# A change to a kernel

A Trainium2 kernel in raw Bass. Each change is traced through the code before it is run; then its result is given, and at the end why.

## The inputs

From the reference program:

~~~python
kernel_name = 'mk_lm_tower_d1_tok_ids256_r4_1782e4'
~~~

The reference program's inputs, by name, type and shape:

~~~text
x: int32 [64, 200]
L0_tok_item_emb: float32 [50001, 64]
L0_tok_pos_emb: float32 [200, 64]
L0_tok_ln0_w: float32 [64]
L0_tok_ln0_b: float32 [64]
L0_tok_cw: float32 [2, 101, 64, 2]
L0_tok_fln_w: float32 [2, 64]
L0_tok_fln_b: float32 [2, 64]
L0_tok_d1_w: float32 [2, 64, 256]
L0_tok_d1_b: float32 [2, 256]
L0_tok_d2_w: float32 [2, 256, 64]
L0_tok_d2_b: float32 [2, 64]
L0_tok_iln_w: float32 [2, 64]
L0_tok_iln_b: float32 [2, 64]
L0_attn_Wq: float32 [64, 512]
L0_attn_Wk: float32 [64, 512]
L0_attn_Wv: float32 [64, 512]
L0_attn_Wo: float32 [512, 64]
L0_ffn_Wr: float32 [64, 8]
L0_ffn_br: float32 [8]
L0_ffn_ln_g: float32 [8, 64]
L0_ffn_ln_b: float32 [8, 64]
L0_ffn_W1: float32 [8, 64, 256]
L0_ffn_b1: float32 [8, 256]
L0_ffn_W2: float32 [8, 256, 64]
L0_ffn_b2: float32 [8, 64]
~~~

## The kernel

This version passes the check below. Parts that the changes do not touch are left out, as marked.

~~~python
from contextlib import ExitStack
import concourse.bass as bass
from concourse import mybir
F32 = mybir.dt.float32
F16 = mybir.dt.float16
I32 = mybir.dt.int32
ALU = mybir.AluOpType
ACT = mybir.ActivationFunctionType
AX_X = mybir.AxisListType.X
RMAX = bass.bass_isa.ReduceOp.max
BATCH = 64
SEQ = 200
HID = 64
DFF = 256
HEADS = 8
EXPERTS = 8
EDIM = 256
LAYERS = 2
P = 128
S = SEQ // 2
TILES = 2 * BATCH
GT = 8
GROUPS = TILES // GT
# ... lines 24 to 29 stand in the diff
CSTEPS = HID // CH
EPS_TOK = 1e-12
EPS_LN = 1e-5
ds = bass.ds
# ... lines 34 to 38 left out
def first(g):
    return isinstance(g, int) and g == 0
# ... lines 41 to 61 left out
def build(nc, x, emb, pos, ln0_w, ln0_b, cw, fln_w, fln_b, d1_w, d1_b, d2_w, d2_b, iln_w, iln_b,
          wq, wk, wv, wo, wr, br, ln_g, ln_b, w1, b1, w2, b2, dft_re, dft_im, eye, selector, iota8,
          kern_dram, out):
    ctx = ExitStack()
    names = {}
    def sem(name):
        if name not in names:
            names[name] = ctx.enter_context(nc.semaphore(name))
        return names[name]
    def sb(stack, name, shape, dt=F32):
# ... lines 72 to 77 stand in the diff
        NHALF, PHALF = sb(ctx, "NHALF", [P, GT]), sb(ctx, "PHALF", [P, GT])
        EPS_T, EPS_L = sb(ctx, "EPS_T", [P, GT]), sb(ctx, "EPS_L", [P, GT])
        D1Z = sb(ctx, "D1Z", [P, LAYERS, 2, DFF])
# ... lines 81 to 92 stand in the diff
        W2S = sb(ctx, "W2S", [P, EXPERTS, 2, HID])
        B1S = sb(ctx, "B1S", [P, EXPERTS, 2])
        B2S = sb(ctx, "B2S", [P, EXPERTS])
        BR = sb(ctx, "BR", [S, EXPERTS])
        SEL = sb(ctx, "SEL", [P, EXPERTS, HID], F16)
        IOTA = sb(ctx, "IOTA", [S, EXPERTS])
        MX = sb(ctx, "MX", [P, 4])
        SC = sb(ctx, "SC", [P, 4])
        with ExitStack() as st:
# ... lines 102 to 107 left out
            GB = sb(st, "GB", [S, LAYERS, HID])
            CW0 = sb(st, "CW0", [S, LAYERS, HID, 2])
            KERN = sb(st, "KERN", [HID, LAYERS, LAGS])
            WX = sb(st, "WX", [HID, 3, HEADS * HID])
            WXT = sb(st, "WXT", [HID, 3, HEADS, 2, HID])
            WO = sb(st, "WO", [HID, HEADS, HID])
            AN = sb(st, "AN", [P, HEADS, HID])
            BN = sb(st, "BN", [P, HEADS, HID])
# ... lines 116 to 118 left out
            LB = sb(st, "LB", [HID, EXPERTS])
            WRN = sb(st, "WRN", [P, EXPERTS])
            MXP = sb(st, "MXP", [P, 4])
            INV = sb(st, "INV", [P, 4])
# ... lines 123 to 131 left out
            SS, RS, RT = (sb(st, f"n_{n}", [S, GT]) for n in ("SS", "RS", "RT"))
# ... lines 133 to 211 left out
            def _(pe):
# ... lines 213 to 228 left out
                for e in range(EXPERTS):
                    for c in range(2):
                        last = nc.tensor.matmul(B1P[:, e, c:c + 1], W1R[:, e, c * P:(c + 1) * P], LB[:, e:e + 1],
                                                start=True, stop=True)
                last.then_inc(sem("b1_done"), 1)
            @block.vector
# ... lines 235 to 258 stand in the diff
                nc.vector.tensor_copy(BN[:], BP_[:]).then_inc(sem("ab_copied"), 1)
                dve.wait_ge(sem("ab_copied"), 2)
                dve.wait_ge(sem("w1_scaled"), 1)
                flat = [AN[:].rearrange("p h d -> p (h d)"), BN[:].rearrange("p h d -> p (h d)"),
                        W1N[:].rearrange("p h d -> p (h d)"), WRN[:]]
# ... lines 264 to 287 stand in the diff
                    xv = xg.rearrange("s (b u) h -> s b u h", u=2)
                    nc.vector.tensor_tensor(xv, xv, POS[:].unsqueeze(1).broadcast_to([S, GT // 2, 2, HID]),
                                            ALU.add).then_inc(sem("pos_added"), 1)
# ... lines 291 to 295 left out
                def scale(g, b):
                    dve.wait_ge(sem("n_sq"), g + 1)
                    count = [NEWTON * g]
                    def link(ins):
                        ins.then_inc(sem("n_newton"), 1)
                        count[0] += 1
                        dve.wait_ge(sem("n_newton"), count[0])
# ... lines 303 to 305 left out
                    link(v.tensor_scalar(RS[:].bitcast(I32), SS[:].bitcast(I32), -0.5, float(0x5F3759DF), ALU.mult, ALU.add))
                    for _ in range(4):
                        link(v.tensor_tensor(RT[:], RS[:], RS[:], ALU.mult))
# ... lines 309 to 323 stand in the diff
                    YP = [pb(st, f"YP{l}_{i}", [S, CH, TILES]) for i in range(NT)]
                    block = st.enter_context(nc.Block())
# ... lines 326 to 361 left out
                with ExitStack() as st:
                    def two(name, shape, dt=F32):
                        return [sb(st, f"{name}{l}_{i}", shape, dt) for i in range(2)]
# ... lines 365 to 371 left out
                    PT = pb(st, f"f_PT{l}", [P, 512])
                    PH = [pb(st, f"f_PH{l}_{i}", [P, 512]) for i in range(4)]
                    PY = [pb(st, f"f_PY{l}_{i}", [P, 512]) for i in range(2)]
                    PR = pb(st, f"f_PR{l}", [S, GT, HID])
# ... lines 376 to 381 stand in the diff
                            nc.vector.reduce_sum(SUM[b][:, k, :], src, AX_X).then_inc(sem(f"f_sum{k}"), 1)
# ... lines 383 to 386 left out
                        def squares(k, g, b):
                            dve.wait_ge(sem(f"f_sq{k}"), gb + g + 1)
                            nc.vector.reduce_sum(SS[b][:, k, :], SQ[b][:, k], AX_X).then_inc(sem(f"f_ss{k}"), 1)
                        def scale(k, g, b, out_):
                            dve.wait_ge(sem(f"f_rs{k}"), gb + g + 1)
                            nc.vector.tensor_tensor(out_, CEN[b][:, k], RS[b][:, k, :].unsqueeze(2).broadcast_to([S, GT, HID]),
                                                    ALU.mult).then_inc(sem(f"f_norm{k}"), 1)
# ... lines 394 to 407 left out
                        def scale_out(g, b):
# ... lines 409 to 412 left out
                            scale(1, g, b, HB[b][:])
                            dve.wait_ge(sem("f_norm1"), gb + g + 1)
                            nc.vector.tensor_tensor(HB[b][:], HB[b][:], LASTW[:].unsqueeze(1).broadcast_to([S, GT, HID]),
# ... lines 416 to 423 stand in the diff
                    @block.scalar
                    def _(act):
                        def square(k, g, b):
                            act.wait_ge(sem(f"f_cen{k}"), gb + g + 1)
                            nc.scalar.activation(SQ[b][:, k], CEN[b][:, k], ACT.Square, scale=HID ** -0.5).then_inc(sem(f"f_sq{k}"), 1)
# ... lines 429 to 434 left out
                        def gelu(g, b):
                            if late(g):
                                act.wait_ge(sem("f_y"), gb + g - 1)
                            for i in range(4):
                                par, c = divmod(i, 2)
# ... lines 440 to 446 stand in the diff
                        def rstd(k, g, b):
                            pool.wait_ge(sem(f"f_ss{k}"), gb + g + 1)
                            nc.gpsimd.tensor_tensor(RS[b][:, k, :], SS[b][:, k, :], EPS_T[0:S, :], ALU.add).then_inc(sem(f"f_var{k}"), 1)
# ... lines 450 to 456 stand in the diff
                            pe.wait_ge(sem("f_norm0"), gb + g + 1)
                            if not first(g):
# ... lines 459 to 480 left out
                        def transpose_out(g, b):
                            pe.wait_ge(sem("f_r"), gb + g + 1)
                            if not first(g):
                                pe.wait_ge(sem("f_cen1"), gb + g)
                            for p in range(GT // 2):
# ... lines 486 to 492 stand in the diff
            SUM, SS, RS = two("a_SUM", [S, PT_]), two("a_SS", [S, PT_]), two("a_RS", [S, PT_])
# ... lines 494 to 504 stand in the diff
            block = st.enter_context(nc.Block())
            def exists(p):
# ... lines 507 to 512 stand in the diff
                    nc.vector.reduce_sum(SUM[b][:], tiles_of(p), AX_X).then_inc(sem("a_sum"), 1)
                    dve.wait_ge(sem("a_sum"), p + 1)
                    nc.vector.scalar_tensor_tensor(CEN[b][:], SUM[b][:].unsqueeze(2).broadcast_to([S, PT_, HID]),
                                                   -1.0 / HID, tiles_of(p), ALU.mult, ALU.add).then_inc(sem("a_cen"), 1)
                def squares(p, b):
                    dve.wait_ge(sem("a_sq"), p + 1)
                    nc.vector.reduce_sum(SS[b][:], SQ[b][:], AX_X).then_inc(sem("a_ss"), 1)
                def scale(p, b):
# ... lines 521 to 523 left out
                    nc.vector.tensor_tensor(XN[b][:], CEN[b][:].unsqueeze(2).broadcast_to([S, PT_, 2, HID]),
# ... lines 525 to 574 stand in the diff
                def rstd(p, b):
                    pool.wait_ge(sem("a_ss"), p + 1)
# ... lines 577 to 583 stand in the diff
                    act.wait_ge(sem("a_cen"), p + 1)
# ... lines 585 to 631 stand in the diff
                    last.then_inc(sem("a_xt"), 1)
                def values(p, b, i):
                    pe.wait_ge(sem("a_l2"), p + 1)
                    if not (isinstance(p, int) and p == 0 and i == 0):
                        pe.wait_ge(sem("a_u_sb"), p * PT_ + i)
# ... lines 637 to 661 stand in the diff
                                                    AT[h % 2][:, bb, jc * SEQ:(jc + 1) * SEQ],
                                                    start=(h == 0 and jc == 0), stop=(h == HEADS - 1 and jc == 1))
                    last.then_inc(sem("a_av"), 1)
                def transpose_out(p, b):
                    pe.wait_ge(sem("a_relu"), p + 1)
# ... lines 667 to 705 stand in the diff
            SUM, SS, RS, RV, VR = (two(f"m_{n}", [S, GT]) for n in ("SUM", "SS", "RS", "RV", "VR"))
            CEN, SQ, XN = two("m_CEN", [S, GT, HID]), two("m_SQ", [S, GT, HID]), two("m_XN", [S, GT, 2, HID])
            H2, L2 = two("m_H2", [P, 2, NC], F16), two("m_L2", [P, 2, NC], F16)
            LOG, EQ, OH1, OH2 = (sb(st, f"m_{n}", [S, GT, EXPERTS]) for n in ("LOG", "EQ", "OH1", "OH2"))
# ... lines 710 to 715 left out
            WT = two("m_WT", [P, 2, NC], F16)
# ... lines 717 to 719 left out
            ACC = two("m_ACC", [P, NC])
# ... lines 721 to 725 left out
            PY = pb(st, "m_PY", [P, 512])
            PW = pb(st, "m_PW", [P, 512])
# ... lines 728 to 730 left out
            def exists(g):
                return not isinstance(g, int) or 0 <= g < GROUPS
            @block.sync
            def _(sp):
                for g in range(GROUPS):
                    sp.wait_ge(sem("m_out"), g + 1)
# ... lines 737 to 743 stand in the diff
                nc.vector.memset(ZERO[:], 0.0).then_inc(sem("m_init"), 1)
                nc.vector.memset(ETILE[:], 2.718281828459045).then_inc(sem("m_init"), 1)
                nc.vector.tensor_copy(EYE16[:], EYE[0:S, 0:S]).then_inc(sem("m_init"), 1)
# ... lines 747 to 749 left out
                def centre(g, b):
                    nc.vector.reduce_sum(SUM[b][:], tiles_of(g), AX_X).then_inc(sem("m_sum"), 1)
                    dve.wait_ge(sem("m_sum"), g + 1)
                    nc.vector.scalar_tensor_tensor(CEN[b][:], SUM[b][:].unsqueeze(2).broadcast_to([S, GT, HID]),
                                                   -1.0 / HID, tiles_of(g), ALU.mult, ALU.add).then_inc(sem("m_cen"), 1)
                def squares(g, b):
                    dve.wait_ge(sem("m_sq"), g + 1)
                    nc.vector.reduce_sum(SS[b][:], SQ[b][:], AX_X).then_inc(sem("m_ss"), 1)
                def scale(g, b):
                    dve.wait_ge(sem("m_rs"), g + 1)
                    nc.vector.tensor_tensor(XN[b][:], CEN[b][:].unsqueeze(2).broadcast_to([S, GT, 2, HID]),
                                            RS[b][:].unsqueeze(2).unsqueeze(3).broadcast_to([S, GT, 2, HID]),
                                            ALU.mult).then_inc(sem("m_norm"), 1)
# ... lines 763 to 767 left out
                def route(g, b, part):
                    step = [NR * g + (0, 7, 13)[part]]
                    def link(ins):
                        ins.then_inc(sem("m_route"), 1)
                        step[0] = step[0] + 1
                        dve.wait_ge(sem("m_route"), step[0])
                    def bc(t):
                        return t[:].unsqueeze(2).broadcast_to([S, GT, EXPERTS])
# ... lines 776 to 788 left out
                    elif part == 1:
# ... lines 790 to 795 left out
                        v.tensor_tensor(DF[:], M2[:], M1[:], ALU.subtract).then_inc(sem("m_diff"), 1)
                    else:
                        dve.wait_ge(sem("m_exp"), g + 1)
# ... lines 799 to 813 stand in the diff
                    dve.wait_ge(sem("m_w"), n + 1)
                    nc.vector.tensor_copy(WBS[e % 2][:], PW[:, 0:NC]).then_inc(sem("m_wbs"), 1)
# ... lines 816 to 870 left out
                    def link(ins):
                        ins.then_inc(sem("m_stat"), 1)
                        step[0] = step[0] + 1
                        pool.wait_ge(sem("m_stat"), step[0])
# ... lines 875 to 882 left out
                    def link(ins):
                        ins.then_inc(sem("m_stat2"), 1)
                        step[0] = step[0] + 1
                        pool.wait_ge(sem("m_stat2"), step[0])
# ... lines 887 to 926 left out
                def square(g, b):
                    act.wait_ge(sem("m_cen"), g + 1)
                    nc.scalar.activation(SQ[b][:], CEN[b][:], ACT.Square, scale=HID ** -0.5).then_inc(sem("m_sq"), 1)
                def high(g, b):
                    act.wait_ge(sem("m_xt"), g + 1)
                    for i in range(2):
                        nc.scalar.copy(H2[b][:, i, :], PT[i][:, 0:NC]).then_inc(sem("m_h2"), 1)
# ... lines 934 to 1062 left out
    consts = {
        "dft_re": (fold * _np.cos(angle)).astype(_np.float32),
        "dft_im": (-fold * _np.sin(angle)).astype(_np.float32),
        "eye": _np.eye(P, dtype=_np.float32),
        "selector": sel,
        "iota8": (_np.arange(EXPERTS) - EXPERTS).astype(_np.float32),
# ... lines 1069 to 1079 left out
~~~

## The check

Each version is built for the chip and then run in the instruction-level simulator with its race detector on. The run must end, and the outputs must be finite and agree with the reference within bounds. A version can fail by a data race, a semaphore race, a deadlock, NaN or inf, wrong values, a read of memory that it has not written, or a refusal by the build. The simulator fills memory that was never written with NaN and refuses most reads of bytes that still belong to an earlier tile. The race detector takes semaphore waits and drains, with what follows from them, as order. Queue order serves between TensorE's matmuls and transposes, except in the row-tile case below; on another engine it does not order a compute instruction's write after an earlier compute instruction's read, whatever the distance. It also counts as data races, when nothing orders them, two engines on one PSUM bank and 32-partition quadrant, reads included; two matmuls from different row tiles of one tiling mode into one bank and quadrant; and two Pool instructions in which different Q7 cores both read or both write the same 16 partitions, the cores being counted from each operand's start partition. A wait on an engine's compute instruction covers its earlier compute instructions. Most reads of SBUF or PSUM bytes last written under another tensor's name are refused, padding included.

## Change 1, to the kernel above

~~~diff
--- before.py
+++ after.py
@@ -24,6 +24,7 @@
 NC = GT // 2 * S
 PT_ = 4
 PAIRS = BATCH // 2
+AHEAD = 2
 NBIN = SEQ // 2 + 1
 LAGS = SEQ + S
 CH = 4
@@ -72,6 +73,7 @@
         return stack.enter_context(nc.sbuf_tensor(name, shape, dt))
     def pb(stack, name, shape, dt=F32):
         return stack.enter_context(nc.psum_tensor(name, shape, dt))
+    zs = ExitStack()
     with ctx:
         X = sb(ctx, "X", [P, TILES, HID])
         EYE = sb(ctx, "EYE", [P, P])
@@ -81,12 +83,13 @@
         D2 = sb(ctx, "D2", [P, LAYERS, 2, HID])
         D1B = sb(ctx, "D1B", [P, LAYERS, 2])
         D2B = sb(ctx, "D2B", [P, LAYERS])
+        BSUM = sb(ctx, "BSUM", [P, HID])
         FW = sb(ctx, "FW", [P, LAYERS])
         FB = sb(ctx, "FB", [P, LAYERS])
         LASTW = sb(ctx, "LASTW", [S, HID])
         LASTB = sb(ctx, "LASTB", [S, HID])
         CBIAS = sb(ctx, "CBIAS", [S, LAYERS, HID])
-        AS = sb(ctx, "AS", [P, HEADS, P], F16)
+        AS = sb(ctx, "AS", [P, HEADS, HID], F16)
         BS = sb(ctx, "BS", [P, HEADS, HID], F16)
         W1S = sb(ctx, "W1S", [P, EXPERTS, EDIM], F16)
         WRS = sb(ctx, "WRS", [P, EXPERTS], F16)
@@ -235,24 +238,25 @@
             def _(dve):
                 nc.vector.memset(D1Z[:], 0.0).then_inc(sem("cleared"), 1)
                 for tile, value in ((NHALF, -0.5), (PHALF, 0.5), (EPS_T, EPS_TOK), (EPS_L, EPS_LN)):
-                    nc.vector.memset(tile[:], value).then_inc(sem("consts"), 1)
+                    nc.vector.memset(tile[:], value)
                 dve.wait_ge(sem("small_loads"), n_small)
+                count = [0]
+                def link(ins):
+                    ins.then_inc(sem("prepared"), 1)
+                    count[0] += 1
+                    dve.wait_ge(sem("prepared"), count[0])
                 for l in range(LAYERS):
                     dve.wait_ge(sem("kernel_summed"), l + 1)
-                    nc.vector.tensor_copy(KERN[:, l, :], KP[:, l, 0:LAGS]).then_inc(sem("k_a"), 1)
-                    dve.wait_ge(sem("k_a"), l + 1)
-                    nc.vector.tensor_scalar(KERN[:, l, S - 1:S], KERN[:, l, S - 1:S], 1.0, None,
-                                            ALU.add).then_inc(sem("k_b"), 1)
-                    dve.wait_ge(sem("k_b"), l + 1)
+                    link(nc.vector.tensor_copy(KERN[:, l, :], KP[:, l, 0:LAGS]))
+                    link(nc.vector.tensor_scalar(KERN[:, l, S - 1:S], KERN[:, l, S - 1:S], 1.0, None, ALU.add))
                     nc.vector.tensor_scalar(KERN[:, l, :], KERN[:, l, :], GAIN[:, l:l + 1], None,
                                             ALU.mult).then_inc(sem("kernel_ready"), 1)
-                    nc.vector.tensor_scalar(CBIAS[:, l, :], CW0[:, l, :, 0], 1.0, None, ALU.add).then_inc(sem("cb_a"), 1)
-                    dve.wait_ge(sem("cb_a"), l + 1)
-                    nc.vector.tensor_tensor(CBIAS[:, l, :], CBIAS[:, l, :], GB[:, l, :], ALU.mult).then_inc(sem("cb_b"), 1)
+                    link(nc.vector.tensor_scalar(CBIAS[:, l, :], CW0[:, l, :, 0], 1.0, None, ALU.add))
+                    nc.vector.tensor_tensor(CBIAS[:, l, :], CBIAS[:, l, :], GB[:, l, :], ALU.mult)
                 nc.vector.tensor_tensor(W1N[:], W1N[:], LG[:].unsqueeze(2).broadcast_to([P, EXPERTS, EDIM]),
                                         ALU.mult).then_inc(sem("w1_scaled"), 1)
                 dve.wait_ge(sem("b1_done"), 1)
-                nc.vector.tensor_tensor(B1S[:], B1S[:], B1P[:], ALU.add).then_inc(sem("b1_ready"), 1)
+                nc.vector.tensor_tensor(B1S[:], B1S[:], B1P[:], ALU.add)
                 dve.wait_ge(sem("a_done"), 1)
                 nc.vector.tensor_copy(AN[:], AP_[:]).then_inc(sem("ab_copied"), 1)
                 dve.wait_ge(sem("b_done"), 1)
@@ -264,24 +268,19 @@
                 for i, w in enumerate(flat):
                     nc.vector.reduce_max(MXP[:, i:i + 1], w, AX_X, apply_absolute_value=True).then_inc(sem("maxima"), 1)
                 dve.wait_ge(sem("max_all"), 1)
-                nc.vector.tensor_scalar(MX[:], MX[:], 1e-30, None, ALU.max).then_inc(sem("mx_guard"), 1)
-                dve.wait_ge(sem("mx_guard"), 1)
-                nc.vector.reciprocal(INV[:], MX[:]).then_inc(sem("mx_inv"), 1)
-                nc.vector.tensor_copy(SC[:], MX[:]).then_inc(sem("sc_a"), 1)
-                dve.wait_ge(sem("sc_a"), 1)
-                nc.vector.tensor_scalar(SC[:, 0:1], SC[:, 0:1], float(HID) ** 0.5, None, ALU.mult).then_inc(sem("sc_b"), 1)
-                dve.wait_ge(sem("mx_inv"), 1)
-                dst = [AS[:, :, 0:HID], BS[:], W1S[:], WRS[:]]
+                link(nc.vector.tensor_scalar(MX[:], MX[:], 1e-30, None, ALU.max))
+                nc.vector.tensor_copy(SC[:, 2:4], MX[:, 2:4])
+                nc.vector.tensor_scalar(SC[:, 0:1], MX[:, 0:1], 0.5 * float(HID) ** 0.5, None, ALU.mult)
+                nc.vector.tensor_scalar(SC[:, 1:2], MX[:, 1:2], 0.5, None, ALU.mult)
+                link(nc.vector.reciprocal(INV[:], MX[:]))
+                dst = [AS[:], BS[:], W1S[:], WRS[:]]
                 src = [AN[:], BN[:], W1N[:], WRN[:]]
                 for i in range(4):
-                    nc.vector.tensor_scalar(src[i], src[i], INV[:, i:i + 1], None, ALU.mult).then_inc(sem("normed"), 1)
-                    dve.wait_ge(sem("normed"), i + 1)
-                    nc.vector.tensor_copy(dst[i], src[i]).then_inc(sem("high"), 1)
-                    dve.wait_ge(sem("high"), i + 1)
-                    nc.vector.tensor_tensor(dst[i][HID:], src[i][HID:], dst[i][HID:], ALU.subtract).then_inc(sem("low"), 1)
-                dve.wait_ge(sem("low"), 4)
-                nc.vector.tensor_copy(AS[:, :, HID:], AS[:, :, 0:HID]).then_inc(sem("a_twice"), 1)
-                dve.wait_ge(sem("a_twice"), 1)
+                    link(nc.vector.tensor_scalar(src[i], src[i], INV[:, i:i + 1], None, ALU.mult))
+                    link(nc.vector.tensor_copy(dst[i], src[i]))
+                    nc.vector.tensor_tensor(dst[i][HID:], src[i][HID:], dst[i][HID:], ALU.subtract)
+                link(nc.vector.reduce_sum(BSUM[:], BN[:].rearrange("p h d -> p d h"), AX_X))
+                nc.vector.tensor_scalar(BSUM[:], BSUM[:], 0.5, None, ALU.mult)
                 def centre(g, b):
                     dve.wait_ge(sem(f"gathered{g}"), 16 * GT)
                     xg = X[0:S, g * GT:(g + 1) * GT, :]
@@ -309,15 +308,15 @@
                         link(v.scalar_tensor_tensor(RT[:], RT[:], -0.5, SS[:], ALU.mult, ALU.mult))
                         link(v.scalar_tensor_tensor(RS[:], RT[:], 1.5, RS[:], ALU.add, ALU.mult))
                     v.tensor_tensor(X[0:S, g * GT:(g + 1) * GT, :], CEN[b][:],
-                                    RS[:].unsqueeze(2).broadcast_to([S, GT, HID]), ALU.mult).then_inc(sem("n_out"), 1)
+                                    RS[:].unsqueeze(2).broadcast_to([S, GT, HID]), ALU.mult)
                 for g in range(GROUPS + 1):
                     if g < GROUPS:
                         centre(g, g % 2)
                     if g > 0:
                         scale(g - 1, (g - 1) % 2)
+        Z = sb(zs, "Z", [P, TILES, HID])
         for l in range(LAYERS):
             with ExitStack() as lay:
-                Z = sb(lay, f"Z{l}", [P, TILES, HID])
                 with ExitStack() as st:
                     NT = 4
                     T = [sb(st, f"T{l}_{i}", [S, CH, SEQ]) for i in range(NT)]
@@ -376,6 +375,7 @@
                     block = st.enter_context(nc.Block())
                     gb = l * GROUPS
                     last_layer = l == LAYERS - 1
+                    count = AHEAD if last_layer else GROUPS
                     @block.vector
                     def _(dve):
                         def centre(k, src, g, b):
@@ -416,8 +416,8 @@
                                                     ALU.mult).then_inc(sem("f_lastw"), 1)
                             dve.wait_ge(sem("f_lastw"), g + 1)
                             nc.vector.tensor_tensor(xg, HB[b][:], LASTB[:].unsqueeze(1).broadcast_to([S, GT, HID]),
-                                                    ALU.add).then_inc(sem("f_lastb"), 1)
-                        pipelined(dve, GROUPS, 2, [
+                                                    ALU.add)
+                        pipelined(dve, count, 2, [
                             (lambda g, b: centre(0, Z[0:S, ds(g * GT, GT), :], g, b), 0), (scale_in, 1), (residual, 2),
                             (lambda g, b: squares(0, g, b), 0), (centre_out, 2), (scale_out, 3),
                             (lambda g, b: squares(1, g, b), 2)])
@@ -440,7 +440,7 @@
                                 act.wait_ge(sem("f_h"), 4 * (gb + g) + i + 1)
                                 nc.scalar.activation(G[b][:, par, c, :], PH[i][:, 0:NC], ACT.Gelu,
                                                      bias=D1B[:, l, c:c + 1]).then_inc(sem("f_gelu"), 1)
-                        pipelined(act, GROUPS, 2, [(lambda g, b: square(0, g, b), 0), (affine, 1),
+                        pipelined(act, count, 2, [(lambda g, b: square(0, g, b), 0), (affine, 1),
                                                    (gelu, 1), (lambda g, b: square(1, g, b), 2)])
                     @block.gpsimd
                     def _(pool):
@@ -450,7 +450,7 @@
                             pool.wait_ge(sem(f"f_var{k}"), gb + g + 1)
                             nc.gpsimd.tensor_tensor(RS[b][:, k, :], RS[b][:, k, :], NHALF[0:S, 0:GT],
                                                     ALU.pow).then_inc(sem(f"f_rs{k}"), 1)
-                        pipelined(pool, GROUPS, 2, [(lambda g, b: rstd(0, g, b), 0), (lambda g, b: rstd(1, g, b), 2)])
+                        pipelined(pool, count, 2, [(lambda g, b: rstd(0, g, b), 0), (lambda g, b: rstd(1, g, b), 2)])
                     @block.tensor
                     def _(pe):
                         def transpose_in(g, b):
@@ -486,7 +486,7 @@
                                 last = nc.tensor.transpose(PR[:, 2 * p:2 * p + 2, :], R[b][:, p * S:(p + 1) * S],
                                                            EYE[:])
                             last.then_inc(sem("f_rt"), 1)
-                        pipelined(pe, GROUPS, 2, [(transpose_in, 1), (transpose_out, 2), (up, 1), (down, 1)])
+                        pipelined(pe, count, 2, [(transpose_in, 1), (transpose_out, 2), (up, 1), (down, 1)])
         with ExitStack() as st:
             def two(name, shape, dt=F32):
                 return [sb(st, f"{name}_{i}", shape, dt) for i in range(2)]
@@ -494,11 +494,21 @@
             CEN, SQ, XN = two("a_CEN", [S, PT_, HID]), two("a_SQ", [S, PT_, HID]), two("a_XN", [S, PT_, 2, HID])
             H2, L2 = two("a_H2", [P, NC], F16), two("a_L2", [P, NC], F16)
             U = two("a_U", [S, PT_, HEADS, HID])
-            TS = two("a_TS", [P, NC], F16)
+            TS = two("a_TS", [P, 2, NC], F16)
             AT = two("a_AT", [S, 2, NC])
             RO = two("a_RO", [P, SEQ])
-            PT = pb(st, "a_PT", [P, 512])
+            XS = two("a_XS", [P, 2])
+            CB = two("a_CB", [P, 1])
             PU = pb(st, "a_PU", [P, 512])
+            PT = PU
+            fSUM, fSS, fRS = (sb(st, f"x_{n}", [S, 2, GT]) for n in ("SUM", "SS", "RS"))
+            fCEN, fSQ = (sb(st, f"x_{n}", [S, 2, GT, HID]) for n in ("CEN", "SQ"))
+            fXN, fHB = (sb(st, f"x_{n}", [S, GT, HID]) for n in ("XN", "HB"))
+            fXT, fR = (sb(st, f"x_{n}", [P, NC]) for n in ("XT", "R"))
+            fG = sb(st, "x_G", [P, 4, NC])
+            PF = pb(st, "x_PF", [P, 512])
+            PFR = PF[0:S, :].rearrange("s (t h) -> s t h", h=HID)
+            L1 = LAYERS - 1
             PTT = pb(st, "a_PTT", [P, 512])
             PO = pb(st, "a_PO", [P, 512])
             PS = [pb(st, f"a_PS{i}", [P, 2, 512]) for i in range(2)]
@@ -507,6 +517,15 @@
                 return not isinstance(p, int) or 0 <= p < PAIRS
             def tiles_of(p):
                 return X[0:S, ds(p * PT_, PT_), :]
+            def grouped(eng, begin, main):
+                begin()
+                main(0)
+                with eng.Fori(1, GROUPS - AHEAD) as g:
+                    main(g)
+                for g in range(GROUPS - AHEAD, GROUPS):
+                    main(g)
+            def fed(g):
+                return not isinstance(g, int) or g + AHEAD < GROUPS
             @block.vector
             def _(dve):
                 def centre(p, b):
@@ -525,50 +544,98 @@
                                             RS[b][:].unsqueeze(2).unsqueeze(3).broadcast_to([S, PT_, 2, HID]),
                                             ALU.mult).then_inc(sem("a_norm"), 1)
                 def low(p, b):
-                    dve.wait_ge(sem("a_h2"), p + 1)
+                    dve.wait_ge(sem("a_h2"), 2 * p + 2)
                     nc.vector.tensor_tensor(L2[b][:], PT[:, 0:NC], H2[b][:], ALU.subtract).then_inc(sem("a_l2"), 1)
                 def values(p, b, i):
                     dve.wait_ge(sem("a_u"), p * PT_ + i + 1)
                     nc.vector.tensor_copy(U[b][:, i, :, :].rearrange("s h d -> s (h d)"),
                                           PU[0:S, :]).then_inc(sem("a_u_sb"), 1)
-                def query_low(n, k):
+                def query_low(n, h):
+                    own, other = slice((h % 2) * HID, (h % 2 + 1) * HID), slice((1 - h % 2) * HID, (2 - h % 2) * HID)
+                    ts = TS[h // 2 % 2]
                     dve.wait_ge(sem("a_tcast"), n + 1)
-                    nc.vector.tensor_tensor(TS[k][HID:, :], PTT[HID:, 0:NC], TS[k][HID:, :],
+                    nc.vector.tensor_tensor(ts[other, h % 2, :], PTT[own, 0:NC], ts[own, h % 2, :],
                                             ALU.subtract).then_inc(sem("a_tlow"), 1)
+                def feed_forward(g, k):
+                    v = nc.vector
+                    zg = Z[0:S, ds((g + AHEAD) * GT, GT), :]
+                    xg = X[0:S, ds((g + AHEAD) * GT, GT), :]
+                    def wide(t):
+                        return t.unsqueeze(2).broadcast_to([S, GT, HID])
+                    if k in (0, 10):
+                        i = k // 10
+                        src = (zg, PFR)[i]
+                        if i:
+                            dve.wait_ge(sem("x_rt"), g + 1)
+                        v.reduce_sum(fSUM[:, i, :], src, AX_X).then_inc(sem(f"x_sum{i}"), 1)
+                        dve.wait_ge(sem(f"x_sum{i}"), g + 1)
+                        v.scalar_tensor_tensor(fCEN[:, i], wide(fSUM[:, i, :]), -1.0 / HID, src, ALU.mult,
+                                               ALU.add).then_inc(sem(f"x_cen{i}"), 1)
+                    if k in (1, 11):
+                        i = k // 10
+                        dve.wait_ge(sem(f"x_sq{i}"), g + 1)
+                        v.reduce_sum(fSS[:, i, :], fSQ[:, i], AX_X).then_inc(sem(f"x_ss{i}"), 1)
+                    if k in (3, 13):
+                        i = k // 10
+                        dve.wait_ge(sem(f"x_rs{i}"), g + 1)
+                        v.tensor_tensor((fXN, fHB)[i][:], fCEN[:, i], wide(fRS[:, i, :]), ALU.mult).then_inc(sem(f"x_norm{i}"), 1)
+                    if k == 9:
+                        dve.wait_ge(sem("x_y"), g + 1)
+                        v.scalar_tensor_tensor(fR[:], PF[:, 0:NC], D2B[:, L1:L1 + 1], fXT[:], ALU.add,
+                                               ALU.add).then_inc(sem("x_r"), 1)
+                    if k == 14:
+                        dve.wait_ge(sem("x_norm1"), g + 1)
+                        v.tensor_tensor(fHB[:], fHB[:], LASTW[:].unsqueeze(1).broadcast_to([S, GT, HID]),
+                                        ALU.mult).then_inc(sem("x_w"), 1)
+                    if k == 15:
+                        dve.wait_ge(sem("x_w"), g + 1)
+                        v.tensor_tensor(xg, fHB[:], LASTB[:].unsqueeze(1).broadcast_to([S, GT, HID]),
+                                        ALU.add).then_inc(sem("x_b"), 1)
+                def constant(p, b):
+                    dve.wait_ge(sem("a_c"), p + 1)
+                    nc.vector.tensor_scalar(CB[b][:], PU[:, 2 * P:2 * P + 1], SC[:, 1:2], None, ALU.mult).then_inc(sem("a_cb"), 1)
                 def add(p):
                     dve.wait_ge(sem("a_ot"), p + 1)
                     xv = tiles_of(p).rearrange("s (b u) d -> s u b d", u=2)
                     nc.vector.tensor_tensor(xv, xv, PU[0:S, 0:2 * P].rearrange("s (u b d) -> s u b d", u=2, b=2),
                                             ALU.add).then_inc(sem("a_added"), 1)
-                def begin(p, b):
-                    if first(p):
-                        centre(0, 0)
-                        squares(0, 0)
-                        scale(0, 0)
-                        low(0, 0)
-                        for i in range(PT_):
-                            values(0, 0, i)
-                        query_low(0, 0)
-                def main(p, b):
-                    nxt, nb = p + 1, 1 - b
-                    for h in range(HEADS):
-                        n = p * HEADS + h
-                        if h < HEADS - 1 or exists(nxt):
-                            query_low(n + 1, (h + 1) % 2)
-                        if h == 2 and exists(p - 1):
-                            add(p - 1)
-                        if exists(nxt):
-                            if h == 0:
-                                centre(nxt, nb)
-                            if h == 1:
-                                squares(nxt, nb)
+                def begin():
+                    centre(0, 0)
+                    squares(0, 0)
+                    scale(0, 0)
+                    low(0, 0)
+                    for i in range(PT_):
+                        values(0, 0, i)
+                    query_low(0, 0)
+                    query_low(1, 1)
+                def main(g):
+                    for b in range(2):
+                        p = 2 * g + b
+                        nxt, nb = p + 1, 1 - b
+                        for h in range(HEADS):
+                            n = p * HEADS + h
+                            if h < HEADS - 2 or exists(nxt):
+                                query_low(n + 2, (h + 2) % HEADS)
                             if h == 2:
-                                scale(nxt, nb)
-                            if h == 4:
-                                low(nxt, nb)
-                            if h >= 4:
-                                values(nxt, nb, h - 4)
-                pipelined(dve, PAIRS, 2, [(begin, 0), (main, 1)])
+                                constant(p, b)
+                            if h == 2 and exists(p - 1):
+                                add(p - 1)
+                            if exists(nxt):
+                                if h == 0:
+                                    if b and not first(g):
+                                        dve.wait_ge(sem("x_b"), g)
+                                    centre(nxt, nb)
+                                if h == 1:
+                                    squares(nxt, nb)
+                                if h == 2:
+                                    scale(nxt, nb)
+                                if h == 4:
+                                    low(nxt, nb)
+                                if h >= 4:
+                                    values(nxt, nb, h - 4)
+                            if fed(g):
+                                feed_forward(g, b * HEADS + h)
+                grouped(dve, begin, main)
                 add(PAIRS - 1)
             @block.gpsimd
             def _(pool):
@@ -577,7 +644,18 @@
                     nc.gpsimd.tensor_tensor(RS[b][:], SS[b][:], EPS_L[0:S, 0:PT_], ALU.add).then_inc(sem("a_var"), 1)
                     pool.wait_ge(sem("a_var"), p + 1)
                     nc.gpsimd.tensor_tensor(RS[b][:], RS[b][:], NHALF[0:S, 0:PT_], ALU.pow).then_inc(sem("a_rs"), 1)
-                pipelined(pool, PAIRS, 2, [(rstd, 0)])
+                def feed_forward(g, i):
+                    pool.wait_ge(sem(f"x_ss{i}"), g + 1)
+                    nc.gpsimd.tensor_tensor(fRS[:, i, :], fSS[:, i, :], EPS_T[0:S, :], ALU.add).then_inc(sem(f"x_var{i}"), 1)
+                    pool.wait_ge(sem(f"x_var{i}"), g + 1)
+                    nc.gpsimd.tensor_tensor(fRS[:, i, :], fRS[:, i, :], NHALF[0:S, :], ALU.pow).then_inc(sem(f"x_rs{i}"), 1)
+                def main(g):
+                    for b in range(2):
+                        if exists(2 * g + b + 1):
+                            rstd(2 * g + b + 1, 1 - b)
+                        if fed(g):
+                            feed_forward(g, b)
+                grouped(pool, lambda: rstd(0, 0), main)
             @block.scalar
             def _(act):
                 def square(p, b):
@@ -585,47 +663,73 @@
                     nc.scalar.activation(SQ[b][:], CEN[b][:], ACT.Square, scale=HID ** -0.5).then_inc(sem("a_sq"), 1)
                 def high(p, b):
                     act.wait_ge(sem("a_xt"), p + 1)
-                    nc.scalar.copy(H2[b][:], PT[:, 0:NC]).then_inc(sem("a_h2"), 1)
-                def query_high(n, k):
-                    act.wait_ge(sem("a_t"), n + 1)
-                    nc.scalar.copy(TS[k][:], PTT[:, 0:NC]).then_inc(sem("a_tcast"), 1)
-                def sigmoid(n, k):
+                    for bb in range(2):
+                        cols = slice(bb * SEQ, (bb + 1) * SEQ)
+                        nc.scalar.activation(H2[b][:, cols], PT[:, cols], ACT.Identity,
+                                             accum_out=XS[b][:, bb:bb + 1]).then_inc(sem("a_h2"), 1)
+                def query_high(pair, h):
+                    own = slice((h % 2) * HID, (h % 2 + 1) * HID)
+                    act.wait_ge(sem("a_t"), pair + 1)
+                    nc.scalar.copy(TS[h // 2 % 2][own, h % 2, :], PTT[own, 0:NC]).then_inc(sem("a_tcast"), 1)
+                def feed_forward(g, k):
+                    if k in (0, 10):
+                        i = k // 10
+                        act.wait_ge(sem(f"x_cen{i}"), g + 1)
+                        nc.scalar.activation(fSQ[:, i], fCEN[:, i], ACT.Square, scale=HID ** -0.5).then_inc(sem(f"x_sq{i}"), 1)
+                    if k == 4:
+                        act.wait_ge(sem("x_xt"), g + 1)
+                        nc.scalar.activation(fXT[:], PF[:, 0:NC], ACT.Identity, bias=FB[:, L1:L1 + 1],
+                                             scale=FW[:, L1:L1 + 1]).then_inc(sem("x_xt_sb"), 1)
+                    if 5 <= k <= 8:
+                        i = k - 5
+                        act.wait_ge(sem("x_h"), 4 * g + i + 1)
+                        nc.scalar.activation(fG[:, i, :], PF[:, 0:NC], ACT.Gelu,
+                                             bias=D1B[:, L1, i % 2:i % 2 + 1]).then_inc(sem("x_g"), 1)
+                def tanh(n, k):
                     act.wait_ge(sem("a_s"), n + 1)
                     if late(n):
                         act.wait_ge(sem("a_av"), n - 1)
-                    nc.scalar.activation(AT[k][:], PS[k][0:S, :, 0:NC], ACT.Sigmoid,
-                                         scale=SC[0:S, 0:1]).then_inc(sem("a_sig"), 1)
+                    nc.scalar.activation(AT[k][:], PS[k][0:S, :, 0:NC], ACT.Tanh,
+                                         scale=SC[0:S, 0:1]).then_inc(sem("a_tanh"), 1)
                 def relu(p, b):
                     act.wait_ge(sem("a_av"), (p + 1) * HEADS)
                     if late(p):
                         act.wait_ge(sem("a_ot"), p - 1)
-                    nc.scalar.activation(RO[b][:], PO[:, 0:SEQ], ACT.Relu, scale=SC[:, 1:2]).then_inc(sem("a_relu"), 1)
-                def begin(p, b):
-                    if first(p):
-                        square(0, 0)
-                        high(0, 0)
-                        query_high(0, 0)
-                def main(p, b):
-                    nxt, nb = p + 1, 1 - b
-                    for h in range(HEADS):
-                        n = p * HEADS + h
-                        if h < HEADS - 1 or exists(nxt):
-                            query_high(n + 1, (h + 1) % 2)
-                        if h == 4 and exists(nxt):
-                            high(nxt, nb)
-                        sigmoid(n, h % 2)
-                        if h == 0 and exists(p - 1):
-                            relu(p - 1, nb)
-                        if exists(nxt) and h == 0:
-                            square(nxt, nb)
-                pipelined(act, PAIRS, 2, [(begin, 0), (main, 1)])
+                    act.wait_ge(sem("a_cb"), p + 1)
+                    nc.scalar.activation(RO[b][:], PO[:, 0:SEQ], ACT.Relu, bias=CB[b][:], scale=SC[:, 1:2]).then_inc(sem("a_relu"), 1)
+                def begin():
+                    square(0, 0)
+                    high(0, 0)
+                    query_high(0, 0)
+                    query_high(0, 1)
+                def main(g):
+                    for b in range(2):
+                        p = 2 * g + b
+                        nxt, nb = p + 1, 1 - b
+                        for h in range(HEADS):
+                            n = p * HEADS + h
+                            k = b * HEADS + h
+                            if h < HEADS - 2 or exists(nxt):
+                                query_high(p * (HEADS // 2) + h // 2 + 1, (h + 2) % HEADS)
+                            if h == 4 and exists(nxt):
+                                high(nxt, nb)
+                            if fed(g) and 4 <= k <= 8:
+                                feed_forward(g, k)
+                            tanh(n, h % 2)
+                            if h == 0 and exists(p - 1):
+                                relu(p - 1, nb)
+                            if h == 0 and exists(nxt):
+                                square(nxt, nb)
+                            if fed(g) and k in (0, 10):
+                                feed_forward(g, k)
+                grouped(act, begin, main)
                 relu(PAIRS - 1, (PAIRS - 1) % 2)
             @block.tensor
             def _(pe):
                 def transpose_in(p, b):
                     pe.wait_ge(sem("a_norm"), p + 1)
                     if not first(p):
-                        pe.wait_ge(sem("a_l2"), p)
+                        pe.wait_ge(sem("a_u_sb"), p * PT_)
                     for i in range(PT_):
                         last = nc.tensor.transpose(PT[:, i * S:(i + 1) * S],
                                                    XN[b][:, i, :, :], EYE[0:S, 0:S])
@@ -637,25 +741,61 @@
                     cols = slice(i * S, (i + 1) * S)
                     nc.tensor.matmul(PU[0:S, :], H2[b][:, cols], BS[:], start=True, stop=False)
                     nc.tensor.matmul(PU[0:S, :], L2[b][:, cols], BS[:], start=False, stop=True).then_inc(sem("a_u"), 1)
-                def query(n, b, h):
-                    if not first(n):
-                        pe.wait_ge(sem("a_tlow"), n)
-                    nc.tensor.matmul(PTT[:, 0:NC], AS[:, h, :], H2[b][:], start=True, stop=False)
-                    nc.tensor.matmul(PTT[:, 0:NC], AS[:, h, :], L2[b][:], start=False, stop=True).then_inc(sem("a_t"), 1)
+                def query(pair, b, h):
+                    if not first(pair):
+                        pe.wait_ge(sem("a_tlow"), 2 * pair)
+                    w = AS[:, h:h + 2, :]
+                    nc.tensor.matmul(PTT[:, 0:NC], w, H2[b][:], start=True, stop=False)
+                    nc.tensor.matmul(PTT[:, 0:NC], w, L2[b][:], start=False, stop=True).then_inc(sem("a_t"), 1)
+                def feed_forward(g, k):
+                    if k == 3:
+                        pe.wait_ge(sem("x_norm0"), g + 1)
+                        if not first(g):
+                            pe.wait_ge(sem("x_cen1"), g)
+                        for p in range(GT // 2):
+                            last = nc.tensor.transpose(PF[:, p * S:(p + 1) * S], fXN[:, 2 * p:2 * p + 2, :], EYE[0:S, 0:S])
+                        last.then_inc(sem("x_xt"), 1)
+                    if 4 <= k <= 7:
+                        i = k - 4
+                        if i == 0:
+                            pe.wait_ge(sem("x_xt_sb"), g + 1)
+                        else:
+                            pe.wait_ge(sem("x_g"), 4 * g + i)
+                        nc.tensor.matmul(PF[:, 0:NC], D1Z[:, L1, i // 2, i % 2 * P:(i % 2 + 1) * P], fXT[:],
+                                         start=True, stop=True).then_inc(sem("x_h"), 1)
+                    if k == 8:
+                        pe.wait_ge(sem("x_g"), 4 * g + 4)
+                        for c in range(2):
+                            for par in range(2):
+                                last = nc.tensor.matmul(PF[par * HID:(par + 1) * HID, 0:NC], D2[:, L1, c, :],
+                                                        fG[:, 2 * par + c, :], start=(c == 0), stop=(c == 1))
+                        last.then_inc(sem("x_y"), 1)
+                    if k == 9:
+                        pe.wait_ge(sem("x_r"), g + 1)
+                        for p in range(GT // 2):
+                            last = nc.tensor.transpose(PFR[:, 2 * p:2 * p + 2, :], fR[:, p * S:(p + 1) * S], EYE[:])
+                        last.then_inc(sem("x_rt"), 1)
                 def scores(n, b, h):
                     pe.wait_ge(sem("a_tlow"), n + 1)
                     if late(n):
-                        pe.wait_ge(sem("a_sig"), n - 1)
+                        pe.wait_ge(sem("a_tanh"), n - 1)
                     for bb in range(2):
                         for jc in range(2):
                             cols = slice((2 * bb + jc) * S, (2 * bb + jc + 1) * S)
                             o = PS[h % 2][0:S, bb, jc * SEQ:(jc + 1) * SEQ]
-                            q = TS[h % 2][:, bb * SEQ:(bb + 1) * SEQ]
+                            q = TS[h // 2 % 2][:, h % 2, bb * SEQ:(bb + 1) * SEQ]
                             nc.tensor.matmul(o, H2[b][:, cols], q, start=True, stop=False)
                             last = nc.tensor.matmul(o, L2[b][:, cols], q, start=False, stop=True)
                     last.then_inc(sem("a_s"), 1)
+                def constant(p, b):
+                    if first(p):
+                        pe.wait_ge(sem("a_u_sb"), PT_)
+                    for bb in range(2):
+                        last = nc.tensor.matmul(PU[bb * HID:(bb + 1) * HID, 2 * P:2 * P + 1], BSUM[:], XS[b][:, bb:bb + 1],
+                                                start=True, stop=True)
+                    last.then_inc(sem("a_c"), 1)
                 def mix(n, b, h):
-                    pe.wait_ge(sem("a_sig"), n + 1)
+                    pe.wait_ge(sem("a_tanh"), n + 1)
                     for jc in range(2):
                         for bb in range(2):
                             last = nc.tensor.matmul(PO[bb * HID:(bb + 1) * HID, 0:SEQ], U[b][:, 2 * bb + jc, h, :],
@@ -667,39 +807,50 @@
                     for u in range(2):
                         last = nc.tensor.transpose(PU[0:S, u * P:(u + 1) * P], RO[b][:, u * S:(u + 1) * S], EYE[:])
                     last.then_inc(sem("a_ot"), 1)
-                def begin(p, b):
-                    if first(p):
-                        transpose_in(0, 0)
-                        for i in range(PT_):
-                            values(0, 0, i)
-                        query(0, 0, 0)
-                def main(p, b):
-                    nxt, nb = p + 1, 1 - b
-                    for h in range(HEADS):
-                        n = p * HEADS + h
-                        if h < HEADS - 1:
-                            query(n + 1, b, h + 1)
-                        elif exists(nxt):
-                            query(n + 1, nb, 0)
-                        scores(n, b, h)
-                        if h > 0:
+                def begin():
+                    transpose_in(0, 0)
+                    for i in range(PT_):
+                        values(0, 0, i)
+                    query(0, 0, 0)
+                def main(g):
+                    for b in range(2):
+                        p = 2 * g + b
+                        nxt, nb = p + 1, 1 - b
+                        for h in range(HEADS):
+                            n = p * HEADS + h
+                            if h % 2 == 0:
+                                pair = p * (HEADS // 2) + h // 2 + 1
+                                if h < HEADS - 2:
+                                    query(pair, b, h + 2)
+                                elif exists(nxt):
+                                    query(pair, nb, 0)
+                            scores(n, b, h)
+                            if h > 0:
+                                if h == 1 and exists(p - 1):
+                                    pe.wait_ge(sem("a_relu"), p)
+                                if h == 1:
+                                    pe.wait_ge(sem("a_u_sb"), (p + 1) * PT_)
+                                mix(n - 1, b, h - 1)
+                            elif exists(p - 1):
+                                mix(n - 1, nb, HEADS - 1)
                             if h == 1 and exists(p - 1):
-                                pe.wait_ge(sem("a_relu"), p)
-                            mix(n - 1, b, h - 1)
-                        elif exists(p - 1):
-                            mix(n - 1, nb, HEADS - 1)
-                        if h == 1 and exists(p - 1):
-                            transpose_out(p - 1, nb)
-                        if exists(nxt):
-                            if h == 3:
-                                transpose_in(nxt, nb)
-                            if h == 4 and exists(p - 1):
-                                pe.wait_ge(sem("a_added"), p)
-                            if h >= 4:
-                                values(nxt, nb, h - 4)
-                pipelined(pe, PAIRS, 2, [(begin, 0), (main, 1)])
+                                transpose_out(p - 1, nb)
+                            if h == 1:
+                                constant(p, b)
+                            if exists(nxt):
+                                if h == 3:
+                                    pe.wait_ge(sem("a_cb"), p + 1)
+                                    if exists(p - 1):
+                                        pe.wait_ge(sem("a_added"), p)
+                                    transpose_in(nxt, nb)
+                                if h >= 4:
+                                    values(nxt, nb, h - 4)
+                            if fed(g):
+                                feed_forward(g, b * HEADS + h)
+                grouped(pe, begin, main)
                 mix(PAIRS * HEADS - 1, (PAIRS - 1) % 2, HEADS - 1)
                 transpose_out(PAIRS - 1, (PAIRS - 1) % 2)
+        zs.close()
         with ExitStack() as st:
             def two(name, shape, dt=F32):
                 return [sb(st, f"{name}_{i}", shape, dt) for i in range(2)]
@@ -737,7 +888,7 @@
                     sp.dma_start(out_v[:, g * GT:(g + 1) * GT, :], OUT[g % 2][:]).then_inc(sem(f"m_stored{g % 2}"), 16)
                 for b in range(2):
                     sp.wait_ge(sem(f"m_stored{b}"), 16 * (GROUPS // 2))
-            NR = 17
+            NR = 20
             @block.vector
             def _(dve):
                 nc.vector.memset(WP[:], 0.0).then_inc(sem("m_init"), 1)
@@ -799,15 +950,12 @@
                         link(v.tensor_scalar(WA[:], EX[:], 1.0, None, ALU.add))
                         link(v.reciprocal(WA[:], WA[:]))
                         link(v.tensor_tensor(WB_[:], EX[:], WA[:], ALU.mult))
-                        v.tensor_tensor(OH1[:], OH1[:], bc(WA), ALU.mult).then_inc(sem("m_oh1"), 1)
+                        link(v.tensor_tensor(OH1[:], OH1[:], bc(WA), ALU.mult))
                         link(v.tensor_tensor(OH2[:], OH2[:], bc(WB_), ALU.mult))
-                        dve.wait_ge(sem("m_oh1"), g + 1)
-                        v.tensor_tensor(WG[:], OH1[:], OH2[:], ALU.add).then_inc(sem("m_wg"), 1)
-                        dve.wait_ge(sem("m_wg"), g + 1)
+                        link(v.tensor_tensor(WG[:], OH1[:], OH2[:], ALU.add))
                         if not first(g):
                             dve.wait_ge(sem("m_wt_ps"), g)
-                        v.tensor_copy(WP[:, :, 0:EXPERTS], WG[:]).then_inc(sem("m_wphigh"), 1)
-                        dve.wait_ge(sem("m_wphigh"), g + 1)
+                        link(v.tensor_copy(WP[:, :, 0:EXPERTS], WG[:]))
                         v.tensor_tensor(WP[:, :, HID:HID + EXPERTS], WG[:], WP[:, :, 0:EXPERTS],
                                         ALU.subtract).then_inc(sem("m_wp"), 1)
                 def weigh(n, e):
~~~

### Trace

1. Hunks in order.
- `AHEAD = 2`; `zs`; new `BSUM [P,64]`; `AS` narrows to `[P,8,64]`.
- Setup DVE: `consts`, `k_a`, `cb_a`, `sc_a`, `low` and others give way to `link` on `prepared`. `SC` columns 0 and 1 gain a factor 0.5, and `BSUM` is formed.
- `n_out` goes, and one `Z` spans both layers and attention.
- Feed-forward: `count` is 2 in the last layer, and `f_lastb` goes.
- Attention: `TS` becomes `[P,2,NC]`; `XS` and `CB` are new; `PT = PU`; `x_*` buffers and bank `PF` are new; loops go through `grouped`. Sigmoid becomes Tanh plus a constant, and queries come in head pairs.
- MoE: `NR` goes from 17 to 20, with chained links.

2. Setup order. `MX` is guarded under `link`; the three `SC` writes touch columns 2:4, 0 and 1, which are disjoint. `INV` is linked before use. For each i, scale and cast are linked, and the subtraction writes only `dst[i][HID:]`. The linked `BSUM` reduction covers those, and the 0.5 multiply follows its wait. `CBIAS` has its first write linked before the second. Could `CEN[0]` in `centre(2)` overwrite what `scale(0)` still reads, now that `n_out` is gone? `centre(2)` increments `pos_added` with its in-place add after `scale(0)`'s last read. The wait that would follow sits in lines 291-295, left out; the in-place add needs one before the reduction reads `X`. The same applies to any hidden wait on a removed name, which the printed lines do not show.

3. Arithmetic. sigmoid(s) = 0.5 + 0.5 tanh(s/2). The scale `0.5 * sqrt(HID) * MX0` gives s/2. The output needs 0.5·MX1·(sum of tanh·U + sum of U). `SC[:,1:2]` is 0.5·MX1 and multiplies `PO` in relu and the constant in `CB`. `XS` holds the column sum of x on both 64-row halves, and `BN` is taken as holding B on both, as the high/low split of `BS` implies. `BSUM^T XS` would be doubled, and the 0.5 on `BSUM` removes that. Columns `bb*200:(bb+1)*200` are tiles 2bb and 2bb+1, one batch. The values agree.

4. Space. PSUM: `PU`, `PF`, `PTT`, `PO` make four banks, and `PS` two tensors of two banks, eight in all. SBUF: `Z` adds 32768 B per partition to attention, where the largest item is `U`, 2 × 8192 B. The persistent printed items are led by `X` at 32768 B, far below about 208 KiB. `zs.close()` comes before the MoE tensors.

5. Query pairs. `w = AS[:, h:h+2, :]` gives M=128: head h in rows 0:64, head h+1 in 64:128. ACT casts the own half and DVE writes PTT own minus cast into the other half. Both inputs start at the same partition, one in PSUM and one in SBUF. Scores contract both halves against duplicated `H2` and `L2`, so which half holds the high part is immaterial. Bank `PTT`: ACT casting head 1 reads quadrants 2-3 while DVE may read 0-1 for head 0. The Trainium skill's PSUM page allows different quadrants of a bank at once. PE's next query waits `a_tlow >= 2*pair`: pair 1 waits 2, and `begin` did lows 0 and 1; pair 4p+4 at h=6 waits 8p+8, and low 8p+7 was issued at h=5.

6. `TS` reuse. Head 4 writes `TS[0]`, last read by scores 0 and 1. `query_high(2, 4)` waits `a_t >= 3`, and PE issues that query at h=2 after scores(1). Ordered.

7. Bank `PU`, the suspicious sharing. At h=1 PE waits `a_u_sb >= (p+1)*PT_` and `a_relu >= p`, runs `transpose_out(p-1)`, then at once `constant(p)` in column 256. Can DVE `add(p-1)` read `PU` while the constant is being written, since `a_ot` is already up? DVE calls `constant(p, b)` first at h=2, and that waits `a_c >= p+1`; `add` sits behind it, so no overlap. At h=3 PE waits `a_cb >= p+1` and `a_added >= p` before `transpose_in`. ACT `high` reads twice, DVE `low` waits `a_h2 >= 2p+2`, and PE `values` waits `a_l2`. That chain is complete.

8. Tail of `PU`: at p=31 no `a_added` wait exists. Final `transpose_out(31)` waits `a_relu` 32, which implies `a_cb` 32, a DVE instruction before `add(30)`. Does anything cover `add(30)`? DVE's head-5 low at h=3 comes after it, and `scores` of head 5 waits `a_tlow` for that. Covered.

9. `CB` and `XS`. `CB[b]` rewritten by constant(p+2) waits `a_c >= p+3`; PE had waited `a_relu >= p+2` before it. `XS[b]` reaches PE through `a_h2`, then `a_l2`. Both are F32, and the two constant matmuls use different column tiles with K=128, not different row tiles.

10. Feed-forward in `PF`. k=3 transpose, ACT k=4; PE k=4 waits `x_xt_sb`; k=5..7 wait `x_g` 4g+1..3; k=8 waits 4g+4; k=9 waits `x_r`; the next k=3 waits `x_cen1 >= g`. At k=8 the two `par` groups lie in different quadrants, so their starts clear nothing of each other. `fXT`, `fR`, `fCEN` and `fG` are rewritten behind that same chain. `fHB`: k=15 reads it, and the next k=13 follows DVE's own `x_b` wait at k=8. Pool operands all start at partition 0.

11. Data for groups. ff(g) writes group g+2 of `X`. At g, b=1, `centre` reads group g+1, written by ff(g-1), and waits `x_b >= g`: g=1 waits 1, g=14 waits 14, the final total. `Fori(1, 14)` covers 1..13, all fed, and 14 and 15 are not. Groups 0 and 1 come from the shortened block. `Z` is written for all groups by layer 1's convolution.

12. Deadlock, a middle trip. h=4: ACT query_high, `high` (needs `a_xt` from PE h=3), ff 4 (`x_xt` from PE k=3), tanh. PE k=3 needs `x_norm0`: DVE k=3 needs `x_rs0`, Pool needs `x_ss0` from k=1, and ACT squared after k=0. PE values at h=4 need `low`, which needs `high`. ACT k=5 needs `x_h` 4g+1 from PE k=4, which needs only `x_xt_sb`. k=8 at b=1,h=0: ACT waits PE k=7; PE k=9 waits DVE k=9, whose `squares` needs ACT's h=0 square. Pool order rstd then ff matches DVE's order. No cycle.

13. MoE: part 2 starts at 13 and now has seven links: WA, WA, WB, OH1, OH2, WG, WP. 13+7 = 20 = `NR`.

14. The body of `pipelined` is left out, so its handling of count 2 with lag 3 cannot be checked; likewise hidden waits. The riskiest new access is `PU` shared by four uses, closed by DVE's `a_c` wait ahead of `add` and PE's `a_cb` and `a_added` waits. No fault was found in the printed lines, so a pass is forecast.

Verdict before the run: it passes the check (chance of passing: 82 in 100).

### Result

The version passed the check.

## Why change 1 passed

A near version failed with a data race:

~~~text
PsumBankConflict: PSUM bank conflict (core 0): DVE READ(a_PO) and the earlier PE WRITE(a_PO) both use PSUM bank 3, partitions 0-31, and nothing orders them: the earlier instruction is PE instruction #655 and engine DVE is only synchronized with PE instructions through #644.
Prior Instruction I-3663 :  PE Matmult out=[dt.float32@a_PO_set:[[512, 64], [1, 200]]] in=[dt.float32@a_AT_1_set+200:[[800, 100], [1, 200]], dt.float32@a_U_0_set+576:[[2048, 100], [1, 64]]] start_tensor_calc=False stop_tensor_calc=False tile_size=(128, 64) tile_position=(0, 0) 
[cut]
~~~

From that version to this one:

~~~diff
--- before.py
+++ after.py
@@ -594,5 +594,5 @@
                 def constant(p, b):
                     dve.wait_ge(sem("a_c"), p + 1)
-                    nc.vector.tensor_scalar(CB[b][:], PO[:, SEQ:SEQ + 1], SC[:, 1:2], None, ALU.mult).then_inc(sem("a_cb"), 1)
+                    nc.vector.tensor_scalar(CB[b][:], PU[:, 2 * P:2 * P + 1], SC[:, 1:2], None, ALU.mult).then_inc(sem("a_cb"), 1)
                 def add(p):
                     dve.wait_ge(sem("a_ot"), p + 1)
@@ -789,6 +789,8 @@
                     last.then_inc(sem("a_s"), 1)
                 def constant(p, b):
+                    if first(p):
+                        pe.wait_ge(sem("a_u_sb"), PT_)
                     for bb in range(2):
-                        last = nc.tensor.matmul(PO[bb * HID:(bb + 1) * HID, SEQ:SEQ + 1], BSUM[:], XS[b][:, bb:bb + 1],
+                        last = nc.tensor.matmul(PU[bb * HID:(bb + 1) * HID, 2 * P:2 * P + 1], BSUM[:], XS[b][:, bb:bb + 1],
                                                 start=True, stop=True)
                     last.then_inc(sem("a_c"), 1)
@@ -828,5 +830,5 @@
                                     pe.wait_ge(sem("a_relu"), p)
                                 if h == 1:
-                                    constant(p, b)
+                                    pe.wait_ge(sem("a_u_sb"), (p + 1) * PT_)
                                 mix(n - 1, b, h - 1)
                             elif exists(p - 1):
@@ -834,6 +836,9 @@
                             if h == 1 and exists(p - 1):
                                 transpose_out(p - 1, nb)
+                            if h == 1:
+                                constant(p, b)
                             if exists(nxt):
                                 if h == 3:
+                                    pe.wait_ge(sem("a_cb"), p + 1)
                                     if exists(p - 1):
                                         pe.wait_ge(sem("a_added"), p)
~~~

The easiest break is the constant term. PE computes it at `h == 1` and DVE reads it later, so PE must not write that bank again before the read.

In the near version the column was `PO[:, SEQ:SEQ + 1]`. The read's own wait was `a_c`, and nothing made PE wait for the read before it went on with `mix` into the same bank. The message names DVE READ(a_PO) against PE #655, with DVE synchronized only through #644. Offset 576 = 512 + 64 in `a_U_0` is tile 1, head 1, so #655 belongs to `mix` of head 1, issued at h=2. The DVE read is the old `constant`, the only printed DVE read of `PO`.

The passing version uses `PU[:, 2 * P:2 * P + 1]`. After `constant`, PE next writes `PU` in `transpose_in` at h=3, behind `pe.wait_ge(sem("a_cb"), p + 1)`. Before it, `pe.wait_ge(sem("a_u_sb"), (p + 1) * PT_)` covers DVE's copies of `values`. `transpose_out` precedes `constant` on PE, so `a_c` covers it. In pair 31 no `transpose_in` follows; the final `transpose_out` waits `a_relu`, and that relu waited `a_cb`.

The rule is the checker's and the PSUM page's: two engines on one bank and quadrant need an order, even at disjoint columns.

On a chip. No chip run of this version is shown, and a pass in the simulator leaves that open.

The trace in hindsight. The forecast was right. Step 7 decided it: it named the shared `PU` bank and closed it with DVE's `a_c` wait and PE's `a_cb` and `a_added` waits at h=3; step 8 closed the last pair. One step is partly false, without effect on the verdict: step 1 says that `consts`, `sc_a` and `low` give way to `link`, but the diff drops their increments and links neither the memsets, nor the copy into `SC`, nor the subtractions; later linked waits cover the last two, as step 2 says of the subtractions. Recounted: eight PSUM banks, 4p+4 waiting 8p+8, `x_b` ending at 14, and 13 + 7 = 20 all hold. Step 2's wait in `centre`, step 3's copy of B on both halves, step 11's convolution writing all of `Z`, and the body of `pipelined` rested on left-out lines; the pass settles these for the simulator only. The SBUF total in step 4 was never formed, and the build settles it.

To carry over. When a small result is parked in a PSUM bank and quadrant that other work shares, find the next write there by PE after it and check that something orders it against the read, such as a wait for the reader's semaphore, a wait that implies it, or the read waiting for that write too; a free column does not help.
